# A change to a kernel

A Trainium2 kernel in Tile for eight cores. Each change is traced through the code before it is run; then its result is given, and at the end why.

## The inputs

From the reference program:

~~~python
kernel_name = 'mk_adaln_d1_jaxref_r4_10b095'
~~~

The reference program's inputs, by name, type and shape, before any split over the cores:

~~~text
L0_attn_x: bfloat16 [8, 1024, 512]
L0_attn_w_q: bfloat16 [512, 512]
L0_attn_b_q: bfloat16 [512]
L0_attn_w_k: bfloat16 [512, 512]
L0_attn_b_k: bfloat16 [512]
L0_attn_w_v: bfloat16 [512, 512]
L0_attn_b_v: bfloat16 [512]
L0_attn_w_o: bfloat16 [512, 512]
L0_attn_b_o: bfloat16 [512]
L0_ffn_gate_w: bfloat16 [32, 512]
L0_ffn_bias_corr: bfloat16 [32]
L0_ffn_up_w: bfloat16 [32, 256, 512]
L0_ffn_down_w: bfloat16 [32, 512, 256]
L0_ffn_shared_up_w: bfloat16 [1024, 512]
L0_ffn_shared_down_w: bfloat16 [512, 1024]
L0_c: bfloat16 [8, 512]
L0_wmod: bfloat16 [512, 3072]
~~~

## The kernel

This version passes the check below.

~~~python
import concourse.bass as bass
import concourse.tile as tile
from concourse import mybir
from concourse.ap import dram_disjoint_views
from concourse.kernels.custom_comms.mesh import (
    MESH_ALLTOALL_FLAT_PATTERN,
    tile_mesh_allgather_device,
    tile_mesh_alltoall_device,
)
from concourse.masks import make_identity
F32 = mybir.dt.float32
F16 = mybir.dt.float16
BF = mybir.dt.bfloat16
I32 = mybir.dt.int32
U32 = mybir.dt.uint32
ALU = mybir.AluOpType
AX = mybir.AxisListType
ACT = mybir.ActivationFunctionType
GRP = [list(range(8))]
D = 512
NT = 8
NEG = -1.0e30
SEC = 1088
ISQ = 1.0 / (32.0**0.5)
EPS = 1e-5
BIG = 1.0e30
def input_shard_spec():
    c8 = ("core_a", "core_b", "hbm")
    return {
        "L0_attn_x": (c8, None, None),
        "L0_c": (c8, None),
        "L0_ffn_up_w": (c8, None, None),
        "L0_ffn_down_w": (c8, None, None),
    }
def kernel(tc, ins, outs):
    nc = tc.nc
    ins = {k: a[:] for k, a in ins.items()}
    out = outs[0][:]
    V, S, G, T, SY = nc.vector, nc.scalar, nc.gpsimd, nc.tensor, nc.sync
    from contextlib import ExitStack
    es = ExitStack()
    es.enter_context(nc.allow_low_precision(reason="exact small integers in fp16"))
    pp = es.enter_context(tc.sbuf_pool(name="pp", bufs=1))
    sm = es.enter_context(tc.sbuf_pool(name="sm", bufs=2))
    dr = es.enter_context(tc.tile_pool(name="dr", bufs=1, space=bass.MemoryType.DRAM))
    psa = es.enter_context(tc.psum_pool(name="psa", bufs=4))
    psb = es.enter_context(tc.psum_pool(name="psb", bufs=3))
    psm = es.enter_context(tc.psum_pool(name="psm", bufs=1))
    def p1t():
        return psa.tile([128, 512], F32, tag="s1", name="s1")
    def p2t():
        return psb.tile([128, 512], F32, tag="s2", name="s2")
    def pav(shape=(128, 512), dt=F32):
        return psm.tile(list(shape), dt, tag="m", name="m")
    def pm(shape=(128, 512), dt=F32):
        return psa.tile(list(shape), dt, tag="s1", name="g1")
    rr = [0]
    def pg(shape=(128, 512), dt=F32):
        rr[0] = (rr[0] + 1) % 8
        k = rr[0]
        if k in (0, 2, 4, 6):
            return psa.tile(list(shape), dt, tag="s1", name="g1")
        if k in (1, 3, 5):
            return psb.tile(list(shape), dt, tag="s2", name="g2")
        return psm.tile(list(shape), dt, tag="m", name="g3")
    ev = [0]
    def evac(dst, src):
        ev[0] += 1
        if ev[0] % 2:
            V.tensor_copy(dst, src)
        else:
            S.copy(dst, src)
    pid_v = V.partition_id()
    es_a = ExitStack()
    pa = es_a.enter_context(tc.sbuf_pool(name="pa", bufs=1))
    rawp = es_a.enter_context(tc.sbuf_pool(name="rawp", bufs=6))
    def raw_a():
        return rawp.tile([128, 2048], BF, tag="raw", name="raw")
    x_sb = pa.tile([128, NT, D], BF, name="x_sb")
    xin = ins["L0_attn_x"][0].rearrange("(t p) d -> p t d", p=128)
    for i in range(0, NT, 2):
        (SY if i % 4 == 0 else S).dma_start(out=x_sb[:, i : i + 2, :], in_=xin[:, i : i + 2, :])
    rows = pa.tile([8, D], BF, name="rows")
    V.memset(rows[:], 0.0)
    S.dma_start(out=rows[3:4, :], in_=ins["L0_c"])
    for r, nm in ((0, "L0_attn_b_q"), (1, "L0_attn_b_k"), (2, "L0_attn_b_v"), (4, "L0_attn_b_o")):
        SY.dma_start(out=rows[r : r + 1, :], in_=ins[nm].unsqueeze(0))
    wmin = ins["L0_wmod"].rearrange("(k p) (m d) -> p m k d", p=128, m=6)
    def ldm(m, q=None):
        t_ = raw_a()
        (q or SY).dma_start(out=t_[:].rearrange("p (k d) -> p k d", k=4), in_=wmin[:, m])
        return t_[:].rearrange("p (k d) -> p k d", k=4)
    def ldw(nm, q):
        t_ = raw_a()
        q.dma_start(out=t_[:].rearrange("p (o i) -> p o i", o=4),
                    in_=ins[nm].rearrange("(o p) i -> p o i", p=128))
        return t_[:].rearrange("p (o i) -> p o i", o=4)
    wm = [ldm(0, S), ldm(1, SY)]
    wq = ldw("L0_attn_w_q", S)
    wk = ldw("L0_attn_w_k", SY)
    wv = ldw("L0_attn_w_v", S)
    wo = ldw("L0_attn_w_o", SY)
    ident = pp.tile([128, 128], F16, name="ident")
    make_identity(nc, ident[:])
    identb = pp.tile([128, 128], BF, name="identb")
    V.tensor_copy(identb[:], ident[:])
    M0 = pa.tile([128, 256], F16, name="M0")
    V.memset(M0[:], 0.5)
    I2 = pp.tile([128, 2, 128], BF, name="I2")
    M2 = pp.tile([128, 2, 128], BF, name="M2")
    M2T = pp.tile([128, 2, 128], BF, name="M2T")
    mfullT = pa.tile([128, 128], BF, name="mfullT")
    V.memset(mfullT[:], 0.0)
    G.affine_select(mfullT[:], mfullT[:], pattern=[[1, 128]], compare_op=ALU.is_ge,
                    fill=NEG, base=0, channel_multiplier=-1)
    mfull = pa.tile([128, 128], BF, name="mfull")
    V.memset(mfull[:], 0.0)
    G.affine_select(mfull[:], mfull[:], pattern=[[-1, 128]], compare_op=ALU.is_ge,
                    fill=NEG, base=0, channel_multiplier=1)
    Qz = pp.tile([128, 8, 1024], F16, tag="Qz", name="Qz")
    Kz = pp.tile([128, 8, 1024], F16, tag="Kz", name="Kz")
    oz = pa.tile([2, 1024], F16, name="oz")
    V.memset(oz[:], 1.0)
    for hf in range(2):
        for t_ in (Qz, Kz):
            G.memset(t_[:, :, hf * 512 : hf * 512 + 512].bitcast(F32), 0.0)
    for v in range(2):
        r = slice(64 * v + 32, 64 * v + 34)
        G.dma_start(out=Kz[r], in_=oz[:].unsqueeze(1).to_broadcast([2, 8, 1024]))
    for src, dst in ((identb, I2), (mfull, M2), (mfullT, M2T)):
        for v in range(2):
            for hf in range(2):
                G.dma_start(out=dst[64 * v : 64 * v + 64, hf, :], in_=src[64 * hf : 64 * hf + 64, :])
    tinc = pp.tile([128, 128], F16, name="tinc")
    V.memset(tinc[:], 1.0)
    ones = pp.tile([128, 128], F16, name="ones")
    V.memset(ones[:], 1.0)
    nhalf = pp.tile([128, NT], F32, name="nhalf")
    V.memset(nhalf[:], -0.5)
    cum = pp.tile([128, 32], F16, name="cum")
    V.memset(cum[:], 0.0)
    send = dr.tile([8, 8, 4, 128], F16, name="send")
    recv = dr.tile([8, 8, 4, 128], F16, name="recv")
    h2all = dr.tile([4, 8, 128, 1024], F16, name="h2all")
    yall = dr.tile([2, 8, 128, 2048], BF, name="yall")
    Vt = pp.tile([128, NT, 16, 33], F16, name="Vt")
    x2 = pp.tile([128, NT, D], F32, name="x2")
    h2T = pp.tile([128, 4, 1024], F16, name="h2T")
    V.memset(Vt[:, :, :, 32:33], 1.0)
    wu = p2t()
    for _ in range(26):
        T.matmul(wu[:, 0:256], lhsT=ident[:], rhs=M0[:], start=True, stop=True)
    xn = pp.tile([128, NT, D], F16, tag="xnh", name="xn")
    hT = pa.tile([128, 4, 1024], F16, name="hT")
    mv = pa.tile([128, NT, 2], F32, name="mv")
    rs = pa.tile([128, NT], F32, name="rs")
    st = pa.tile([128, NT, 6], F32, name="st")
    def ln1(i0, i1):
        for i in range(i0, i1):
            V.bn_stats(st[:, i], x_sb[:, i])
            V.bn_aggr(mv[:, i], st[:, i])
        G.tensor_scalar(rs[:, i0:i1], mv[:, i0:i1, 1], EPS, None, op0=ALU.add)
        G.tensor_tensor(rs[:, i0:i1], rs[:, i0:i1], nhalf[:, i0:i1], op=ALU.pow)
    def xnorm(i0, i1):
        for i in range(i0, i1):
            V.tensor_scalar(xn[:, i], x_sb[:, i], mv[:, i, 0:1], rs[:, i : i + 1],
                            op0=ALU.subtract, op1=ALU.mult)
    ln1(0, 4)
    ln1(4, 8)
    xnorm(0, 4)
    xnorm(4, 8)
    G.affine_select(tinc[:], tinc[:], pattern=[[1, 128]], compare_op=ALU.is_ge,
                    fill=0.0, base=0, channel_multiplier=-1)
    iota32 = pp.tile([128, 32], F32, name="iota32")
    G.iota(iota32[:], pattern=[[1, 32]], base=0, channel_multiplier=0,
           allow_small_or_imprecise_dtypes=True)
    adr2 = pp.tile([128, 32], F32, name="adr2")
    G.iota(adr2[:], pattern=[[512, 8], [4096, 2], [2, 2]], base=0, channel_multiplier=0,
           allow_small_or_imprecise_dtypes=True)
    sval = pp.tile([128, 2], F32, name="sval")
    G.iota(sval[:], pattern=[[1, 2]], base=0, channel_multiplier=2,
           allow_small_or_imprecise_dtypes=True)
    iota256 = pp.tile([64, 256], F16, name="iota256")
    G.iota(iota256[:], pattern=[[1, 256]], base=0, channel_multiplier=0,
           allow_small_or_imprecise_dtypes=True)
    m1 = pp.tile([64, 8, 8], F32, name="m1")
    V.memset(m1[:], 1.0)
    G.affine_select(m1[:], m1[:], pattern=[[8, 8], [0, 8]], compare_op=ALU.is_gt, fill=0.0,
                    base=0, channel_multiplier=-1)
    c7 = pp.tile([64, 8], F32, name="c7")
    V.memset(c7[:], 0.0)
    G.affine_select(c7[:], c7[:], pattern=[[-8, 8]], compare_op=ALU.not_equal, fill=1.0,
                    base=-7, channel_multiplier=1)
    t7 = pp.tile([64, 1], F32, name="t7")
    V.tensor_reduce(t7[:], c7[:], axis=AX.X, op=ALU.add)
    V.tensor_scalar(m1[:].rearrange("p a b -> p (a b)"), m1[:].rearrange("p a b -> p (a b)"), t7[:], None, op0=ALU.mult)
    m2 = pp.tile([64, 64], F32, name="m2")
    V.memset(m2[:], 0.0)
    G.affine_select(m2[:], m2[:], pattern=[[1, 64]], compare_op=ALU.not_equal, fill=1.0,
                    base=-1, channel_multiplier=-1)
    V.memset(m2[:].rearrange("p (c t) -> p c t", c=8)[:, :, 0:1], 0.0)
    V.tensor_tensor(m2[:], m2[:], m1[:].rearrange("p a b -> p (a b)"), op=ALU.add)
    rbi = pp.tile([1, 64], F32, name="rbi")
    G.iota(rbi[:], pattern=[[256, 8], [2048, 4], [1, 2]], base=0, channel_multiplier=0,
           allow_small_or_imprecise_dtypes=True)
    one1 = pp.tile([1, 1], F32, name="one1")
    V.memset(one1[:], 1.0)
    bef = pp.tile([128, 8, 8], F32, name="bef")
    V.memset(bef[:], 1.0)
    G.affine_select(bef[:], bef[:], pattern=[[1, 8], [-1, 8]], compare_op=ALU.is_gt, fill=0.0,
                    base=0, channel_multiplier=0)
    plt = pp.tile([128, 8], F32, name="plt")
    V.tensor_copy(plt[:], bef[:, bass.ds(pid_v, 1), :].rearrange("p a b -> p (a b)"))
    pc = pg((128, 4, 8), BF)
    for k in range(4):
        T.transpose(pc[:, k, :], rows[:, k * 128 : (k + 1) * 128], identb[:8, :8])
    bcol = pp.tile([128, 4, 5], F32, name="bcol")
    V.tensor_copy(bcol[:], pc[:, :, 0:5])
    bqs = pp.tile([128, 4], F32, name="bqs")
    V.tensor_scalar(bqs[:], bcol[:, :, 0], ISQ, None, op0=ALU.mult)
    se = pa.tile([128, 4], F32, name="se")
    S.activation(se[:], bcol[:, :, 3], ACT.Exp, scale=-1.0)
    V.tensor_scalar(se[:], se[:], 1.0, None, op0=ALU.add)
    V.reciprocal(se[:], se[:])
    scol = pa.tile([128, 4], F16, name="scol")
    V.tensor_tensor(scol[:], se[:], bcol[:, :, 3], op=ALU.mult)
    sbc = pa.tile([128, 4, 128], F16, name="sbc")
    V.tensor_copy(sbc[:], scol[:].unsqueeze(2).to_broadcast([128, 4, 128]))
    bvb = pa.tile([128, 4, 128], F16, name="bvb")
    V.tensor_copy(bvb[:], bcol[:, :, 2].unsqueeze(2).to_broadcast([128, 4, 128]))
    modc = pp.tile([128, 4, 4], F32, name="modc")
    def modcol(m, slot, w, one):
        p = pg((128, 4))
        for db in range(4):
            for k in range(4):
                T.matmul(p[:, db : db + 1], lhsT=w[:, k, db * 128 : (db + 1) * 128],
                         rhs=scol[:, k : k + 1], start=(k == 0), stop=(k == 3))
        V.tensor_scalar(modc[:, slot], p[:], 1.0 if one else 0.0, None, op0=ALU.add)
    modcol(0, 0, wm[0], False)
    modcol(1, 1, wm[1], True)
    def hT_blk(hf, db):
        p = pg((128, 512), F16)
        for q in range(4):
            T.transpose(p[:, q * 128 : (q + 1) * 128],
                        xn[:, hf * 4 + q, db * 128 : (db + 1) * 128], ident[:])
        o = hT[:, db, hf * 512 : hf * 512 + 512]
        if db % 2:
            V.tensor_scalar(o, p[:], modc[:, 1, db : db + 1], modc[:, 0, db : db + 1],
                            op0=ALU.mult, op1=ALU.add)
        else:
            S.activation(o, p[:], ACT.Identity, bias=modc[:, 0, db : db + 1],
                         scale=modc[:, 1, db : db + 1])
    def wtrans(w, dst, kb, idt):
        p = pg((128, 512), w.dtype)
        for ob in range(4):
            T.transpose(p[:, ob * 128 : (ob + 1) * 128], w[:, ob, kb * 128 : (kb + 1) * 128], idt[:])
        evac(dst[:, kb], p[:])
    wqT = pa.tile([128, 4, D], BF, name="wqT")
    wkT = pa.tile([128, 4, D], BF, name="wkT")
    wvT = pa.tile([128, 4, D], BF, name="wvT")
    woT = pp.tile([128, 4, D], F16, name="woT")
    for kb in range(4):
        wtrans(wq, wqT, kb, identb)
    for kb in range(4):
        wtrans(wk, wkT, kb, identb)
    for db in range(4):
        hT_blk(0, db)
    qps = {}
    def qk_blk(hf, which, ot):
        w, dst, sc, bias = ((wqT, Qz, ISQ, bqs[:]), (wkT, Kz, 1.0, bcol[:, :, 1]))[which]
        if ot == 0:
            qps[which] = pa.tile([128, 4, 512], F16, tag="qp", name="qp", bufs=2)
        qp = qps[which]
        p = pg()
        for k in range(4):
            T.matmul(p[:], lhsT=w[:, k, ot * 128 : (ot + 1) * 128],
                     rhs=hT[:, k, hf * 512 : hf * 512 + 512], start=(k == 0), stop=(k == 3))
        if ot % 2:
            V.tensor_scalar(qp[:, ot], p[:], sc, bias[:, ot : ot + 1], op0=ALU.mult, op1=ALU.add)
        else:
            S.activation(qp[:, ot], p[:], ACT.Identity, bias=bias[:, ot : ot + 1], scale=sc)
        if ot == 3:
            for r in range(4):
                (SY if r % 2 else G).dma_start(
                    out=dst[64 * (r % 2) : 64 * (r % 2) + 32, r // 2 :: 2, hf * 512 : hf * 512 + 512],
                    in_=qp[32 * r : 32 * r + 32, :, :])
    def v_blk(blk):
        p = pg()
        for k in range(4):
            T.matmul(p[:], lhsT=hT[:, k, blk * 128 : (blk + 1) * 128], rhs=wvT[:, k],
                     start=(k == 0), stop=(k == 3))
        evac(Vt[:, blk, :, 0:32], p[:].rearrange("p (h d) -> p h d", h=16))
    for ot in range(4):
        qk_blk(0, 0, ot)
    for ot in range(4):
        qk_blk(0, 1, ot)
    early = [lambda kb=kb: wtrans(wv, wvT, kb, identb) for kb in range(4)]
    early += [lambda b=b: v_blk(b) for b in range(4)]
    gac = pp.tile([128, 2, 4], F32, name="gac")
    sbr = pp.tile([128, D], F16, name="sbr")
    cbr = pp.tile([128, D], F16, name="cbr")
    gb = pp.tile([128, D], F32, name="gb")
    wos = pa.tile([128, 4, D], F16, name="wos")
    bcorr = pa.tile([128, 32], BF, name="bcorr")
    gw = pa.tile([32, D], BF, name="gw")
    xbias = pa.tile([128, D], F32, name="xbias")
    biasf = pp.tile([128, 32], F32, name="biasf")
    gT = pp.tile([128, 4, 32], BF, name="gT")
    rowb = pp.tile([64, 1], F32, name="rowb")
    SY.dma_start(out=bcorr[:], in_=ins["L0_ffn_bias_corr"].partition_broadcast(128))
    SY.dma_start(out=gw[:], in_=ins["L0_ffn_gate_w"])
    def clamp_col(m, slot, w):
        p = pg((128, 4))
        for db in range(4):
            for k in range(4):
                T.matmul(p[:, db : db + 1], lhsT=w[:, k, db * 128 : (db + 1) * 128],
                         rhs=scol[:, k : k + 1], start=(k == 0), stop=(k == 3))
        a = sm.tile([128, 4], F32, tag="sgn", name="sgn")
        V.tensor_scalar(a[:], p[:], 0.0, None, op0=ALU.is_ge)
        V.tensor_scalar(a[:], a[:], 2.0, -1.0, op0=ALU.mult, op1=ALU.add)
        V.tensor_tensor(gac[:, slot], p[:], a[:], op=ALU.mult)
        V.scalar_tensor_tensor(gac[:, slot], gac[:, slot], 0.25, a[:], op0=ALU.max, op1=ALU.mult)
    def row_of(col, p, start, stop):
        c_ = sm.tile([128, 4, 128], F16, tag="cbc", name="cbc")
        V.tensor_copy(c_[:], col.unsqueeze(2).to_broadcast([128, 4, 128]))
        for b in range(4):
            T.matmul(p[:, b * 128 : (b + 1) * 128], lhsT=c_[:, b], rhs=ident[:], start=start, stop=start or (stop and b == 3))
    wml = {}
    def j_ga():
        clamp_col(2, 0, wml[2])
        for ob in range(4):
            V.tensor_scalar(wos[:, ob], wo[:, ob], gac[:, 0, ob : ob + 1], None, op0=ALU.mult)
    def j_xb():
        gbo = sm.tile([128, 4], F32, tag="gbo", name="gbo")
        V.tensor_tensor(gbo[:], gac[:, 0], bcol[:, :, 4], op=ALU.mult)
        p = pg()
        for k in range(4):
            T.matmul(p[:], lhsT=bvb[:, k], rhs=woT[:, k], start=(k == 0), stop=False)
        row_of(gbo[:], p, False, True)
        V.tensor_copy(xbias[:], p[:])
        for i in range(NT):
            G.tensor_tensor(x2[:, i], x_sb[:, i], xbias[:], op=ALU.add)
    def j_row(col, dst):
        p = pg()
        row_of(col, p, True, True)
        evac(dst, p[:])
    def j_gate():
        V.tensor_copy(biasf[:], bcorr[:])
        p = pg((128, 4, 32), BF)
        for k in range(4):
            T.transpose(p[:, k, :], gw[:, k * 128 : (k + 1) * 128], identb[:32, :32])
        V.tensor_copy(gT[:], p[:])
        p = pg((64, 1))
        T.matmul(p[:], lhsT=rbi[:], rhs=one1[:], start=True, stop=True)
        V.tensor_copy(rowb[:], p[:])
    def j_ld(m):
        wml[m] = ldm(m)
    j_ld(2)
    j_ld(3)
    h2t_ = [None]
    def j_h2t():
        h2t_[0] = pp.tile([128, NT, D], F16, tag="xnh", name="h2t")
    jobs = [j_ga] + [lambda kb=kb: wtrans(wos, woT, kb, ident) for kb in range(4)] + [j_xb]
    jobs += [lambda db=db: hT_blk(1, db) for db in range(4)] + [j_h2t]
    jobs += [lambda ot=ot: qk_blk(1, 1, ot) for ot in range(4)]
    jobs += [lambda: modcol(3, 2, wml[3], False), lambda: j_ld(4), lambda: modcol(4, 3, wml[4], True),
             lambda: j_row(modc[:, 2], sbr[:]), lambda: j_row(modc[:, 3], cbr[:]), j_gate]
    jobs += [lambda ot=ot: qk_blk(1, 0, ot) for ot in range(4)]
    jobs += [lambda b=b: v_blk(b) for b in range(4, 8)]
    jobs += [lambda: j_ld(5), lambda: clamp_col(5, 1, wml[5]), lambda: j_row(gac[:, 1], gb[:])]
    late = {}
    def open_late():
        es_a.close()
        pw = es.enter_context(tc.sbuf_pool(name="pw", bufs=1))
        late["suT"] = pw.tile([128, 4, 1024], BF, name="suT")
        late["sdT"] = pw.tile([128, 8, 512], BF, name="sdT")
        late["euT"] = pw.tile([128, 4, 4, 256], BF, name="euT")
        late["edT"] = pw.tile([128, 4, 2, 512], BF, name="edT")
        r2 = pw.tile([128, 4, 2048], BF, name="rawt2")
        pr = es_b.enter_context(tc.sbuf_pool(name="pr", bufs=1))
        r1 = pr.tile([128, 4, 2048], BF, name="rawt1")
        late["raws"] = [r1[:, n] for n in range(4)] + [r2[:, n] for n in range(4)]
    es_b = ExitStack()
    rsrc = []
    for h in range(2):
        rsrc.append((ins["L0_ffn_up_w"][2 * h : 2 * h + 2].flatten().rearrange("(o p i) -> p o i", p=128, i=512), 4))
        rsrc.append((ins["L0_ffn_down_w"][2 * h : 2 * h + 2].flatten().rearrange("(o p i) -> p o i", p=128, i=256), 8))
    for h in range(2):
        rsrc.append((ins["L0_ffn_shared_up_w"][h * 512 : h * 512 + 512, :].rearrange("(o p) i -> p o i", p=128), 4))
    for h in range(2):
        rsrc.append((ins["L0_ffn_shared_down_w"][:, h * 512 : h * 512 + 512].rearrange("(o p) i -> p o i", p=128), 4))
    def load_raw(n):
        src, o = rsrc[n]
        SY.dma_start(out=late["raws"][n].rearrange("p (o i) -> p o i", o=o), in_=src)
    def wjob(n, kb):
        w = late["raws"][n].rearrange("p (o i) -> p o i", o=rsrc[n][1])
        euT, edT, suT, sdT = (late[k] for k in ("euT", "edT", "suT", "sdT"))
        if n >= 6 and kb == 0:
            for ob in range(4):
                V.tensor_scalar(w[:, ob], w[:, ob], gac[:, 1, ob : ob + 1], None, op0=ALU.mult)
        p = pg((128, 512), BF)
        for ob in range(4):
            if n in (1, 3):
                src = w[:, (kb // 2) * 4 + ob, (kb % 2) * 128 : (kb % 2) * 128 + 128]
            else:
                src = w[:, ob, kb * 128 : kb * 128 + 128]
            T.transpose(p[:, ob * 128 : (ob + 1) * 128], src, identb[:])
        if n in (0, 2):
            evac(euT[:, n : n + 2, kb, :], p[:].rearrange("p (j h) -> p j h", j=2))
        elif n in (1, 3):
            evac(edT[:, n - 1 + kb // 2, kb % 2, :], p[:])
        elif n in (4, 5):
            evac(suT[:, kb, (n - 4) * 512 : (n - 4) * 512 + 512], p[:])
        else:
            evac(sdT[:, (n - 6) * 4 + kb, :], p[:])
    mxs = {}
    def pass1(n):
        if n >= 64:
            return
        i, u = units[n]
        if u == 0:
            mxs[i] = sm.tile([128, 2, 2, 8], F32, tag="mx", name="mx", bufs=3)
        w_all = (i + 1) * 128
        nch = (w_all + 511) // 512
        for c in range(nch):
            w = min(512, w_all - 512 * c)
            last = c == nch - 1
            for v in range(2):
                r = slice(64 * v, 64 * v + 64)
                ss = p1t()
                T.matmul(ss[:, :w], lhsT=Qz[r, u, i * 128 : (i + 1) * 128],
                         rhs=Kz[r, u, c * 512 : c * 512 + w], start=True, stop=not last)
                yield
                if last:
                    for hf in range(2):
                        o = w - 128 + 64 * hf
                        T.matmul(ss[:, o:w], lhsT=I2[r, hf], rhs=M2[r, hf, 64 * hf :],
                                 start=False, stop=(hf == 1))
                V.tensor_reduce(mxs[i][:, c, v, u : u + 1], ss[:, :w], axis=AX.X, op=ALU.max)
                yield
        if u == 7:
            maxfin(i)
    def maxfin(i):
        mx = mxs[i]
        if i >= 4:
            V.tensor_tensor(mx[:, 0], mx[:, 0], mx[:, 1], op=ALU.max)
        hl = sm.tile([128, 2, 2, 8], F16, tag="hl", name="hl")
        V.tensor_scalar(hl[:, :, 0, :], mx[:, 0], -1.0, None, op0=ALU.mult)
        V.scalar_tensor_tensor(hl[:, :, 1, :], mx[:, 0], -1.0, hl[:, :, 0, :],
                               op0=ALU.mult, op1=ALU.subtract)
        p = pm((32, 128), F16)
        T.transpose(p[:], hl[:].rearrange("p a b c -> p (a b c)"), ident[:])
        mT = sm.tile([32, 128], F16, tag="mT", name="mT")
        V.tensor_copy(mT[:], p[:])
        for v in range(2):
            SY.dma_start(out=Qz[64 * v + 32 : 64 * v + 34, :, i * 128 : (i + 1) * 128],
                         in_=mT[v * 16 : v * 16 + 16, :])
    def pass2(n):
        i, u = units[n]
        P = Ps[n] = pp.tile([128, 2, 1024], F16, tag="P", name="P", bufs=4)
        nb = i + 1
        for c in range(0, nb, 4):
            cn = min(4, nb - c)
            for v in (1, 0):
                r = slice(64 * v, 64 * v + 64)
                ss = p2t()
                for b in range(cn):
                    kb = c + b
                    T.matmul(ss[:, b * 128 : (b + 1) * 128], lhsT=Kz[r, u, kb * 128 : (kb + 1) * 128],
                             rhs=Qz[r, u, i * 128 : (i + 1) * 128], start=True, stop=(kb != i))
                yield
                if c + cn > i:
                    b = i - c
                    for hf in (1, 0):
                        T.matmul(ss[:, b * 128 : b * 128 + 64 + 64 * hf], lhsT=I2[r, hf],
                                 rhs=M2T[r, hf, : 64 + 64 * hf], start=False, stop=(hf == 0))
                S.activation(P[:, v, c * 128 : (c + cn) * 128], ss[:, : cn * 128], ACT.Exp)
                yield
    ons = {}
    ots = {}
    dump = [None]
    def av(i, u, P):
        if u % 4 == 0:
            full = pav((128, 512))
            ots[i] = full[:, 0:264].rearrange("p (h d) -> p h d", h=8)
            dump[0] = full[:, 264:512]
        if u == 0:
            ons[i] = sm.tile([128, 512], F16, tag="on", name="on")
        o = ots[i]
        for v in range(2):
            hh = (2 * u + v) % 8
            for kb in range(i + 1):
                T.matmul(o[:, hh, :], lhsT=P[:, v, kb * 128 : (kb + 1) * 128],
                         rhs=Vt[:, kb, 2 * u + v, :], start=(kb == 0), stop=(kb == i))
        if u % 4 == 3:
            half = u // 4
            rc = sm.tile([128, 8], F32, tag="rc", name="rc")
            V.reciprocal(rc[:], o[:, :, 32])
            V.tensor_tensor(
                ons[i][:, half * 256 : half * 256 + 256].rearrange("p (h d) -> p h d", h=8),
                o[:, :, 0:32], rc[:].unsqueeze(2).to_broadcast([128, 8, 32]), op=ALU.mult)
    e_all = pp.tile([128, NT, 32], F32, name="e_all")
    xns = {}
    def epilogue(i):
        on = ons[i]
        p = pm((128, 4, 128), F16)
        for k in range(4):
            T.transpose(p[:, k, :], on[:, k * 128 : (k + 1) * 128], ident[:])
        oT = sm.tile([128, 4, 128], F16, tag="oT", name="oT")
        S.copy(oT[:], p[:])
        p = pm()
        for k in range(4):
            T.matmul(p[:], lhsT=oT[:, k], rhs=woT[:, k], start=(k == 0), stop=(k == 3))
        V.tensor_tensor(x2[:, i], p[:], x2[:, i], op=ALU.add)
        st2 = sm.tile([128, 6], F32, tag="st2", name="st2")
        mv2 = sm.tile([128, 2], F32, tag="mv2", name="mv2")
        rs2 = sm.tile([128, 1], F32, tag="rs2", name="rs2")
        V.bn_stats(st2[:], x2[:, i])
        V.bn_aggr(mv2[:], st2[:])
        G.tensor_scalar(rs2[:], mv2[:, 1:2], EPS, None, op0=ALU.add)
        G.tensor_tensor(rs2[:], rs2[:], nhalf[:, 0:1], op=ALU.pow)
        xn2 = sm.tile([128, 512], F16, tag="xn2", name="xn2")
        V.tensor_scalar(xn2[:], x2[:, i], mv2[:, 0:1], rs2[:], op0=ALU.subtract, op1=ALU.mult)
        xns[i] = xn2
        E = V if i == 7 else G
        E.tensor_tensor(h2t_[0][:, i], xn2[:], cbr[:], op=ALU.mult)
        E.tensor_tensor(h2t_[0][:, i], h2t_[0][:, i], sbr[:], op=ALU.add)
        if i % 2 == 1:
            ii = i // 2
            tile_mesh_allgather_device(
                tc, h2all[ii], h2t_[0][:, i - 1 : i + 1].rearrange("p a d -> p (a d)"),
                "R p f -> S R p f", replica_groups=GRP, stream="h2")
    def epilogue2(i):
        xn2 = xns[i]
        p = pm((128, 4, 128), F16)
        for k in range(4):
            T.transpose(p[:, k, :], xn2[:, k * 128 : (k + 1) * 128], ident[:])
        for k in range(4):
            S.activation(h2T[:, k, i * 128 : (i + 1) * 128], p[:, k, :], ACT.Identity,
                         bias=modc[:, 2, k : k + 1], scale=modc[:, 3, k : k + 1])
        p = pm((128, 32))
        for k in range(4):
            T.matmul(p[:], lhsT=h2T[:, k, i * 128 : (i + 1) * 128], rhs=gT[:, k], start=(k == 0), stop=(k == 3))
        S.activation(e_all[:, i], p[:], ACT.Exp, scale=-1.0)
    sc_all = pp.tile([128, NT, 32], F32, name="sc_all")
    sel = pp.tile([128, NT, 32], F16, name="sel")
    mk_all = pp.tile([128, NT, 36], F32, name="mk_all")
    m4_all = pp.tile([128, NT, 8], F32, name="m4_all")
    pos_all = pp.tile([128, NT, 32], F32, name="pos_all")
    def routing(i0, i1):
        n = i1 - i0
        e = e_all[:, i0:i1]
        sc = sc_all[:, i0:i1]
        V.tensor_scalar(e, e, 1.0, None, op0=ALU.add)
        V.reciprocal(sc, e)
        s2 = sm.tile([128, n, 32], F32, tag="s2", name="s2")
        V.tensor_tensor(s2[:], sc, biasf[:].unsqueeze(1).to_broadcast([128, n, 32]), op=ALU.add)
        g4 = s2[:].rearrange("p n (g a b) -> p (n g) a b", g=8, a=2)
        mxp = sm.tile([128, n * 8, 2], F32, tag="mxp", name="mxp")
        mnp = sm.tile([128, n * 8, 2], F32, tag="mnp", name="mnp")
        V.tensor_tensor(mxp[:], g4[:, :, :, 0], g4[:, :, :, 1], op=ALU.max)
        V.tensor_tensor(mnp[:], g4[:, :, :, 0], g4[:, :, :, 1], op=ALU.min)
        t1 = sm.tile([128, n * 8], F32, tag="t1", name="t1")
        t2 = sm.tile([128, n * 8], F32, tag="t2", name="t2")
        t3 = sm.tile([128, n * 8], F32, tag="t3", name="t3")
        gs = sm.tile([128, n, 12], F32, tag="gs", name="gs")
        V.tensor_tensor(t1[:], mxp[:, :, 0], mxp[:, :, 1], op=ALU.min)
        V.tensor_tensor(t2[:], mnp[:, :, 0], mnp[:, :, 1], op=ALU.max)
        V.tensor_tensor(t3[:], mxp[:, :, 0], mxp[:, :, 1], op=ALU.max)
        V.tensor_tensor(t1[:], t1[:], t2[:], op=ALU.max)
        V.memset(gs[:, :, 8:12], -BIG)
        V.tensor_tensor(gs[:, :, 0:8], t1[:].rearrange("p (n g) -> p n g", n=n),
                        t3[:].rearrange("p (n g) -> p n g", n=n), op=ALU.add)
        g8 = sm.tile([128, n, 8], F32, tag="g8", name="g8")
        gm = sm.tile([128, n, 12], F32, tag="gm", name="gm")
        for t in range(n):
            V.max(g8[:, t], gs[:, t, 0:8])
        V.memset(g8[:, :, 4:8], -BIG)
        for t in range(n):
            V.match_replace(gm[:, t], in_to_replace=g8[:, t], in_values=gs[:, t], imm_value=BIG)
        gk = sm.tile([128, n, 8], F32, tag="gk", name="gk")
        V.tensor_scalar(gk[:], gm[:, :, 0:8], BIG, None, op0=ALU.is_equal)
        mk = mk_all[:, i0:i1]
        V.memset(mk[:, :, 32:36], -BIG)
        V.tensor_tensor(mk[:, :, 0:32].rearrange("p n (g a) -> p n g a", g=8),
                        s2[:].rearrange("p n (g a) -> p n g a", g=8),
                        gk[:].unsqueeze(3).to_broadcast([128, n, 8, 4]), op=ALU.mult)
        m8 = m4_all[:, i0:i1]
        m8s = sm.tile([128, n, 8], F32, tag="m8s", name="m8s")
        mr = sm.tile([128, n, 36], F32, tag="mr", name="mr")
        for t in range(n):
            V.max(m8[:, t], mk[:, t, 0:32])
        V.tensor_copy(m8s[:, :, 0:4], m8[:, :, 0:4])
        V.memset(m8s[:, :, 4:8], -BIG)
        for t in range(n):
            V.match_replace(mr[:, t], in_to_replace=m8s[:, t], in_values=mk[:, t], imm_value=BIG)
        V.tensor_scalar(sel[:, i0:i1], mr[:, :, 0:32], BIG, None, op0=ALU.is_equal)
        for t in range(n):
            p = pm((32, 128))
            T.matmul(p[:], lhsT=sel[:, i0 + t], rhs=tinc[:], start=True, stop=False)
            T.matmul(p[:], lhsT=cum[:], rhs=ones[:], start=False, stop=True)
            pT = sm.tile([32, 128], F16, tag="pT", name="pT")
            S.copy(pT[:], p[:])
            SY.dma_start(out=send[:, i0 + t], in_=pT[:])
            p = pm((128, 32))
            T.matmul(p[:], lhsT=tinc[:], rhs=sel[:, i0 + t], start=True, stop=False)
            T.matmul(p[:], lhsT=ones[:], rhs=cum[:], start=False, stop=True)
            S.copy(pos_all[:, i0 + t], p[:])
            G.tensor_tensor(cum[:], cum[:], sel[:, i0 + t], op=ALU.add)
    units = [(i, u) for i in range(NT) for u in range(8)]
    LOOK = 14
    for n in range(LOOK):
        for _ in pass1(n):
            pass
        for _ in range(2):
            if early:
                early.pop(0)()
    deferred = {}
    def defer(n, fn):
        deferred.setdefault(n, []).append(fn)
    def after_av(n):
        i, u = units[n]
        if u == 7:
            defer(n + 3, lambda: epilogue(i))
            defer(n + 4, lambda: epilogue2(i))
            if i == 2:
                defer(n + 6, lambda: routing(0, 3))
            if i == 5:
                defer(n + 6, lambda: routing(3, 6))
            if i >= 6:
                defer(n + 6, lambda: routing(i, i + 1))
    Ps = {}
    lo = [0]
    HEAT = 0
    for n in range(64 + 3):
        g2 = pass2(n) if n < 64 else iter(())
        g1 = pass1(n + LOOK)
        live = [g1, g2]
        while live:
            for g in list(live):
                if next(g, "end") == "end":
                    live.remove(g)
        if n >= 3 and n % 2 == 1:
            for m in (n - 3, n - 2):
                av(*units[m], Ps.pop(m))
                for _ in range(HEAT):
                    T.matmul(dump[0], lhsT=identb[:], rhs=woT[:, 0, 0:248], start=True, stop=True)
                after_av(m)
        for fn in deferred.pop(n, []):
            fn()
        if jobs:
            for _ in range(3):
                if jobs:
                    jobs.pop(0)()
            if not jobs:
                open_late()
                lo[0] = n + 1
        elif (n - lo[0]) % 4 == 3 and (n - lo[0]) // 4 < 8:
            load_raw((n - lo[0]) // 4)
    for n in sorted(deferred):
        for fn in deferred[n]:
            fn()
    tile_mesh_alltoall_device(tc, recv[:].rearrange("c t j p -> (c t j p)"), send[:].rearrange("o t j p -> (o t j p)"),
                              MESH_ALLTOALL_FLAT_PATTERN,
                              sizes={"S": 8}, replica_groups=GRP, stream="tab")
    cntb = pp.tile([128, 32], F32, name="cntb")
    p = pg((128, 32))
    T.matmul(p[:], lhsT=ones[:], rhs=cum[:], start=True, stop=True)
    V.tensor_copy(cntb[:], p[:])
    call = pp.tile([128, 8, 32], F32, name="call")
    tile_mesh_allgather_device(tc, call[:], cntb[:], "R p f -> S p R f", replica_groups=GRP, stream="cnt")
    for n in (0, 1, 2, 3):
        for kb in range(4):
            wjob(n, kb)
    es_b.close()
    pc_ = es.enter_context(tc.sbuf_pool(name="pc", bufs=2))
    CL = pc_.tile([64, 4, 128], F16, name="CL", bufs=1)
    SY.dma_start(out=CL[:], in_=recv[:].rearrange("c t j p -> (c t) j p"))
    le = pc_.tile([64, 4], F32, name="le", bufs=1)
    V.tensor_copy(le[:], CL[:, :, 127])
    p = pg((64, 2, 4))
    T.matmul(p[:, 0], lhsT=m1[:].rearrange("p a b -> p (a b)"), rhs=le[:], start=True, stop=True)
    T.matmul(p[:, 1], lhsT=m2[:], rhs=le[:], start=True, stop=True)
    gst = pc_.tile([64, 2, 4], F32, name="gst", bufs=1)
    V.tensor_copy(gst[:], p[:])
    gen = pc_.tile([64, 4], F32, name="gen", bufs=1)
    V.tensor_tensor(gen[:], gst[:, 0], le[:], op=ALU.add)
    GA = pc_.tile([64, 4, 129], F32, name="GA", bufs=1)
    V.tensor_tensor(GA[:, :, 0:128], CL[:], gst[:, 0].unsqueeze(2).to_broadcast([64, 4, 128]), op=ALU.add)
    V.tensor_copy(GA[:, :, 128:129], rowb[:].unsqueeze(1).to_broadcast([64, 4, 1]))
    rowu = pc_.tile([128, 4, 2], U32, name="rowu", bufs=1)
    h2rows = h2all[:].rearrange("a r p (b d) -> (a r p b) d", b=2)
    for j in range(4):
        oh = pc_.tile([64, 256], F32, tag="oh", name="oh")
        V.tensor_scalar(oh[:], iota256[:], gst[:, 1, j : j + 1], None, op0=ALU.is_ge)
        V.scalar_tensor_tensor(oh[:], iota256[:], gen[:, j : j + 1], oh[:], op0=ALU.is_lt, op1=ALU.mult)
        for hf in range(2):
            p = pg((128, 129))
            T.matmul(p[:], lhsT=oh[:].rearrange("p (s b) -> p b s", b=2)[:, hf], rhs=GA[:, j], start=True, stop=True)
            w_ = pc_.tile([128, 128], F32, tag="w_", name="w_")
            wi = pc_.tile([128, 1], F32, tag="wi", name="wi")
            V.tensor_scalar(w_[:], p[:, 0:128], sval[:, hf : hf + 1], None, op0=ALU.is_le, op1=ALU.add, accum_out=wi[:])
            V.scalar_tensor_tensor(rowu[:, j, hf : hf + 1], wi[:], 2.0, p[:, 128:129], op0=ALU.mult, op1=ALU.add)
    euT, edT = late["euT"], late["edT"]
    yrows = yall[:].rearrange("a r p (b d) -> (a r p b) d", b=4)
    for jj in range(2):
        ye = pp.tile([128, 2, 1024], F16, tag="P", name="ye", bufs=4)[:].bitcast(BF).rearrange("p a (b d) -> p (a b) d", b=2)
        for jl in range(2):
            j = 2 * jj + jl
            xeT = pc_.tile([128, 4, 256], F16, tag="xeT", name="xeT")
            for hf in range(2):
                xe = pc_.tile([128, 512], F16, tag="xe", name="xe", bufs=4)
                G.indirect_dma_start(
                    out=xe[:], out_offset=None, in_=h2rows,
                    in_offset=bass.IndirectOffsetOnAxis(ap=rowu[:, j, hf : hf + 1], axis=0),
                    bounds_check=8191, oob_is_err=False)
                p = pg((128, 4, 128), F16)
                for k in range(4):
                    T.transpose(p[:, k], xe[:, k * 128 : (k + 1) * 128], ident[:])
                evac(xeT[:, :, hf * 128 : hf * 128 + 128], p[:])
            p = pg((128, 2, 256))
            for hb in range(2):
                for k in range(4):
                    T.matmul(p[:, hb], lhsT=euT[:, j, k, hb * 128 : hb * 128 + 128], rhs=xeT[:, k],
                             start=(k == 0), stop=(k == 3))
            er = pc_.tile([128, 2, 256], F16, tag="er", name="er")
            S.activation(er[:], p[:], ACT.Relu)
            hd = pc_.tile([128, 2, 256], BF, tag="hd", name="hd")
            V.tensor_tensor(hd[:], er[:], er[:], op=ALU.mult)
            for hf in range(2):
                p = pg()
                for hb in range(2):
                    T.matmul(p[:], lhsT=hd[:, hb, hf * 128 : hf * 128 + 128], rhs=edT[:, j, hb],
                             start=(hb == 0), stop=(hb == 1))
                evac(ye[:, jl * 2 + hf], p[:])
        tile_mesh_allgather_device(tc, yall[jj], ye.rearrange("p a d -> p (a d)"),
                                   "R p f -> S R p f", replica_groups=GRP, stream="y")
    base = pc_.tile([128, 32], F32, name="base", bufs=1)
    cm = pc_.tile([128, 32, 8], F32, name="cm", bufs=1)
    V.tensor_tensor(cm[:], call[:].rearrange("p c e -> p e c"),
                    plt[:].unsqueeze(1).to_broadcast([128, 32, 8]), op=ALU.mult)
    V.tensor_reduce(base[:], cm[:], axis=AX.X, op=ALU.add)
    yrow = pc_.tile([128, NT, 4], U32, name="yrow", bufs=1)
    wz = pc_.tile([128, NT, 4], F32, name="wz", bufs=1)
    x8 = pc_.tile([128, NT, 8], U32, name="x8", bufs=1)
    for t in range(NT):
        V.max_index(x8[:, t], in_max=m4_all[:, t], in_values=mk_all[:, t, 0:32])
    ek = pc_.tile([128, NT, 4], F32, name="ek", bufs=1)
    V.tensor_copy(ek[:], x8[:, :, 0:4])
    gp = pc_.tile([128, NT, 32], F32, name="gp", bufs=1)
    V.scalar_tensor_tensor(gp[:], pos_all[:], -1.0, base[:].unsqueeze(1).to_broadcast([128, NT, 32]),
                           op0=ALU.add, op1=ALU.add)
    gv = pc_.tile([128, NT, 32], F32, name="gv", bufs=1)
    V.tensor_scalar(gv[:], gp[:], 256.0, None, op0=ALU.is_lt)
    gi = pc_.tile([128, NT, 32], I32, name="gi", bufs=1)
    gf = pc_.tile([128, NT, 32], F32, name="gf", bufs=1)
    V.tensor_copy(gi[:], gp[:])
    V.tensor_scalar(gi[:], gi[:], 1, None, op0=ALU.bitwise_and)
    V.tensor_copy(gf[:], gi[:])
    V.scalar_tensor_tensor(gp[:], gp[:], 2.0, gf[:], op0=ALU.mult, op1=ALU.subtract)
    V.tensor_tensor(gp[:], gp[:], adr2[:].unsqueeze(1).to_broadcast([128, NT, 32]), op=ALU.add)
    V.tensor_tensor(gp[:], gp[:], gv[:], op=ALU.mult)
    V.tensor_tensor(gv[:], gv[:], sc_all[:], op=ALU.mult)
    for i0 in (0, 4):
        oh4 = pc_.tile([128, 4, 4, 32], F16, tag="oh4", name="oh4", bufs=1)
        V.tensor_tensor(oh4[:], iota32[:].unsqueeze(1).unsqueeze(1).to_broadcast([128, 4, 4, 32]),
                        ek[:, i0 : i0 + 4].unsqueeze(3).to_broadcast([128, 4, 4, 32]), op=ALU.is_equal)
        t5 = pc_.tile([128, 4, 4, 32], F32, tag="t5", name="t5", bufs=1)
        yr = pc_.tile([128, 4, 4], F32, tag="yr", name="yr")
        V.tensor_tensor(t5[:], oh4[:], gp[:, i0 : i0 + 4].unsqueeze(2).to_broadcast([128, 4, 4, 32]), op=ALU.mult)
        V.tensor_reduce(yr[:], t5[:], axis=AX.X, op=ALU.add)
        V.tensor_copy(yrow[:, i0 : i0 + 4], yr[:])
        V.tensor_tensor(t5[:], oh4[:], gv[:, i0 : i0 + 4].unsqueeze(2).to_broadcast([128, 4, 4, 32]), op=ALU.mult)
        V.tensor_reduce(wz[:, i0 : i0 + 4], t5[:], axis=AX.X, op=ALU.add)
        V.tensor_tensor(t5[:], oh4[:], sc_all[:, i0 : i0 + 4].unsqueeze(2).to_broadcast([128, 4, 4, 32]), op=ALU.mult)
        ws = pc_.tile([128, 4], F32, tag="ws", name="ws")
        V.tensor_reduce(ws[:], t5[:], axis=AX.XY, op=ALU.add)
        V.tensor_scalar(ws[:], ws[:], 1e-20, None, op0=ALU.add)
        V.reciprocal(ws[:], ws[:])
        V.tensor_scalar(ws[:], ws[:], 2.5, None, op0=ALU.mult)
        V.tensor_tensor(wz[:, i0 : i0 + 4], wz[:, i0 : i0 + 4], ws[:].unsqueeze(2).to_broadcast([128, 4, 4]), op=ALU.mult)
    suT, sdT = late["suT"], late["sdT"]
    for n in (4, 5, 6, 7):
        for kb in range(4):
            wjob(n, kb)
    hid = pp.tile([128, 8, 1024], F16, tag="Qz", name="hid")
    def shared_up(hc, hf):
        p = pg()
        for k in range(4):
            T.matmul(p[:], lhsT=suT[:, k, hc * 128 : (hc + 1) * 128], rhs=h2T[:, k, hf * 512 : hf * 512 + 512],
                     start=(k == 0), stop=(k == 3))
        r = pc_.tile([128, 512], F16, tag="shr", name="shr")
        S.activation(r[:], p[:], ACT.Relu)
        V.tensor_tensor(hid[:, hc, hf * 512 : hf * 512 + 512], r[:], r[:], op=ALU.mult)
    def shared_down(i):
        p = pg()
        for k in range(8):
            T.matmul(p[:], lhsT=hid[:, k, i * 128 : (i + 1) * 128], rhs=sdT[:, k], start=(k == 0), stop=(k == 7))
        V.tensor_tensor(x2[:, i], p[:], x2[:, i], op=ALU.add)
    for hf in range(2):
        for hc in range(8):
            shared_up(hc, hf)
        for i in range(hf * 4, hf * 4 + 4):
            shared_down(i)
    for ii in range(4):
        ot = pc_.tile([128, 2, 512], BF, tag="ot", name="ot")
        for a in range(2):
            i = 2 * ii + a
            p = pg()
            yt = pp.tile([128, 2, 1024], F16, tag="P", name="yt", bufs=4)[:].bitcast(BF).rearrange("p a (b d) -> p (a b) d", b=2)
            for k in range(4):
                yg = yt[:, k]
                G.indirect_dma_start(
                    out=yg, out_offset=None, in_=yrows,
                    in_offset=bass.IndirectOffsetOnAxis(ap=yrow[:, i, k : k + 1], axis=0),
                    bounds_check=8191, oob_is_err=False)
                dg = pc_.tile([128, 128], F16, tag="dg", name="dg", bufs=4)
                V.tensor_scalar(dg[:], ident[:], wz[:, i, k : k + 1], None, op0=ALU.mult)
                T.matmul(p[:], lhsT=dg[:], rhs=yg, start=(k == 0), stop=(k == 3))
            t6 = pc_.tile([128, 512], F32, tag="t6", name="t6")
            V.tensor_tensor(t6[:], p[:], gb[:], op=ALU.mult)
            V.tensor_tensor(ot[:, a], t6[:], x2[:, i], op=ALU.add)
        og_ = pp.tile([128, 8, 1024], F16, tag="Qz" if ii % 2 else "Kz", name="og")
        og = og_[:].bitcast(BF)
        tile_mesh_allgather_device(tc, og, ot[:].rearrange("p a d -> p (a d)"),
                                   "R p f -> S p R f", replica_groups=GRP, stream="o")
        for a in range(2):
            i = 2 * ii + a
            (SY if a else S).dma_start(out=out[:, i * 128 : (i + 1) * 128, :].rearrange("r p d -> p r d"),
                         in_=og[:, :, a * 512 : (a + 1) * 512])
    es.close()
~~~

## The check

Each version is built for the chip and then run in the instruction-level simulator with its race detector on. The run must end, and the outputs must be finite and agree with the reference within bounds. A version can fail by a data race, a semaphore race, a deadlock, NaN or inf, wrong values, a read of memory that it has not written, or a refusal by the build. The simulator fills memory that was never written with NaN and refuses most reads of bytes that still belong to an earlier tile. Tile gives a tile its slot at its first write; tiles of one tag take their slots in the order in which the code first writes them, while other ready work may be reordered; a deadlock over slots is found when the kernel is built.

## Change 1, to the kernel above

~~~diff
--- before.py
+++ after.py
@@ -7,7 +7,10 @@
     tile_mesh_allgather_device,
     tile_mesh_alltoall_device,
 )
+from concourse.kernels.custom_comms.operand import get_peer_info
+from concourse.libnrt import PhysicalAddress
 from concourse.masks import make_identity
+from concourse.replica_groups import logical_to_physical_core_id
 F32 = mybir.dt.float32
 F16 = mybir.dt.float16
 BF = mybir.dt.bfloat16
@@ -371,16 +374,17 @@
     late = {}
     def open_late():
         es_a.close()
-        pw = es.enter_context(tc.sbuf_pool(name="pw", bufs=1))
+        pw = es_w.enter_context(tc.sbuf_pool(name="pw", bufs=1, reuse_waits="tile"))
         late["suT"] = pw.tile([128, 4, 1024], BF, name="suT")
         late["sdT"] = pw.tile([128, 8, 512], BF, name="sdT")
         late["euT"] = pw.tile([128, 4, 4, 256], BF, name="euT")
         late["edT"] = pw.tile([128, 4, 2, 512], BF, name="edT")
         r2 = pw.tile([128, 4, 2048], BF, name="rawt2")
-        pr = es_b.enter_context(tc.sbuf_pool(name="pr", bufs=1))
+        pr = es_b.enter_context(tc.sbuf_pool(name="pr", bufs=1, reuse_waits="tile"))
         r1 = pr.tile([128, 4, 2048], BF, name="rawt1")
         late["raws"] = [r1[:, n] for n in range(4)] + [r2[:, n] for n in range(4)]
     es_b = ExitStack()
+    es_w = ExitStack()
     rsrc = []
     for h in range(2):
         rsrc.append((ins["L0_ffn_up_w"][2 * h : 2 * h + 2].flatten().rearrange("(o p i) -> p o i", p=128, i=512), 4))
@@ -673,7 +677,7 @@
         for kb in range(4):
             wjob(n, kb)
     es_b.close()
-    pc_ = es.enter_context(tc.sbuf_pool(name="pc", bufs=2))
+    pc_ = es.enter_context(tc.sbuf_pool(name="pc", bufs=2, side="right", reuse_waits="tile"))
     CL = pc_.tile([64, 4, 128], F16, name="CL", bufs=1)
     SY.dma_start(out=CL[:], in_=recv[:].rearrange("c t j p -> (c t) j p"))
     le = pc_.tile([64, 4], F32, name="le", bufs=1)
@@ -802,30 +806,47 @@
             shared_up(hc, hf)
         for i in range(hf * 4, hf * 4 + 4):
             shared_down(i)
-    for ii in range(4):
-        ot = pc_.tile([128, 2, 512], BF, tag="ot", name="ot")
-        for a in range(2):
-            i = 2 * ii + a
-            p = pg()
-            yt = pp.tile([128, 2, 1024], F16, tag="P", name="yt", bufs=4)[:].bitcast(BF).rearrange("p a (b d) -> p (a b) d", b=2)
-            for k in range(4):
-                yg = yt[:, k]
-                G.indirect_dma_start(
-                    out=yg, out_offset=None, in_=yrows,
-                    in_offset=bass.IndirectOffsetOnAxis(ap=yrow[:, i, k : k + 1], axis=0),
-                    bounds_check=8191, oob_is_err=False)
-                dg = pc_.tile([128, 128], F16, tag="dg", name="dg", bufs=4)
-                V.tensor_scalar(dg[:], ident[:], wz[:, i, k : k + 1], None, op0=ALU.mult)
-                T.matmul(p[:], lhsT=dg[:], rhs=yg, start=(k == 0), stop=(k == 3))
-            t6 = pc_.tile([128, 512], F32, tag="t6", name="t6")
-            V.tensor_tensor(t6[:], p[:], gb[:], op=ALU.mult)
-            V.tensor_tensor(ot[:, a], t6[:], x2[:, i], op=ALU.add)
-        og_ = pp.tile([128, 8, 1024], F16, tag="Qz" if ii % 2 else "Kz", name="og")
-        og = og_[:].bitcast(BF)
-        tile_mesh_allgather_device(tc, og, ot[:].rearrange("p a d -> p (a d)"),
-                                   "R p f -> S p R f", replica_groups=GRP, stream="o")
-        for a in range(2):
-            i = 2 * ii + a
-            (SY if a else S).dma_start(out=out[:, i * 128 : (i + 1) * 128, :].rearrange("r p d -> p r d"),
-                         in_=og[:, :, a * 512 : (a + 1) * 512])
+    es_w.close()
+    pog = es.enter_context(tc.sbuf_pool(name="pog", bufs=1, reuse_waits="tile"))
+    ogs = [pp.tile([128, 8, 1024], F16, tag="Kz", name="og")[:].bitcast(BF)[:, 0:7]]
+    ogs += [pog.tile([128, 7, 1024], BF, name=f"og{k}")[:] for k in range(3)]
+    def routed(i, ot):
+        p = pg()
+        yt = pp.tile([128, 2, 1024], F16, tag="P", name="yt", bufs=4)[:].bitcast(BF).rearrange("p a (b d) -> p (a b) d", b=2)
+        for k in range(4):
+            yg = yt[:, k]
+            G.indirect_dma_start(
+                out=yg, out_offset=None, in_=yrows,
+                in_offset=bass.IndirectOffsetOnAxis(ap=yrow[:, i, k : k + 1], axis=0),
+                bounds_check=8191, oob_is_err=False)
+            dg = pc_.tile([128, 128], F16, tag="dg", name="dg", bufs=4)
+            V.tensor_scalar(dg[:], ident[:], wz[:, i, k : k + 1], None, op0=ALU.mult)
+            T.matmul(p[:], lhsT=dg[:], rhs=yg, start=(k == 0), stop=(k == 3))
+        t6 = pc_.tile([128, 512], F32, tag="t6", name="t6")
+        V.tensor_tensor(t6[:], p[:], gb[:], op=ALU.mult)
+        V.tensor_tensor(ot, t6[:], x2[:, i], op=ALU.add)
+    with tc.collective(replica_groups=GRP, shared_outs=ogs, sems=4) as cc:
+        for ii in range(4):
+            ot = pc_.tile([128, 2, 512], BF, tag="ot", name="ot", bufs=2)
+            og = ogs[ii]
+            for a in range(2):
+                routed(2 * ii + a, ot[:, a])
+            for arm in tc.SwitchCoreId([mybir.EngineType.Pool, mybir.EngineType.SP], n=256):
+                node = arm.node_id_4
+                r = arm.logical % 8
+                cores = [PhysicalAddress.from_phys(logical_to_physical_core_id(arm.logical - r + q, node), node_id=node)
+                         for q in range(8)]
+                if r:
+                    peer = get_peer_info(arm.pa, cores[0])
+                    cc.remote_dma(og[:, r - 1], ot[:].rearrange("p a d -> p (a d)"), remote_sem=cc.sems[ii],
+                                  pid=peer.peer_pid, routing_id=peer.peer_routing_id, dma_engine_mask=peer.peer_dma_mask)
+                else:
+                    cc.wait_entry_barrier(synchronizes=[og])
+                    n_inc = sum(bin(get_peer_info(c, cores[0]).peer_dma_mask).count("1") for c in cores[1:])
+                    cc.wait_inc(cc.sems[ii], n_inc, acquire=[og])
+                    SY.dma_start(out=out[0, ii * 256 : ii * 256 + 256, :].rearrange("(a p) d -> p a d", p=128), in_=ot[:])
+                    for a in range(2):
+                        i = 2 * ii + a
+                        SY.dma_start(out=out[1:, i * 128 : (i + 1) * 128, :].rearrange("r p d -> p r d"),
+                                     in_=og[:, :, a * 512 : (a + 1) * 512])
     es.close()
~~~

### Trace

1. Hunks in order.
 - Imports: `get_peer_info`, `PhysicalAddress` and `logical_to_physical_core_id`, used only in the tail.
 - `open_late`: pool `pw` moves from `es` to a new `es_w`; `pw` and `pr` get `reuse_waits="tile"`. Shapes do not change.
 - `es_w = ExitStack()` is added after `es_b`.
 - `pc_`: `side="right", reuse_waits="tile"`.
 - Tail: `es_w.close()`, pool `pog`, four landing buffers `ogs` (one of tag `Kz`, three in `pog`). Four allgathers of stream "o" are removed. In their place stands one `tc.collective` with `sems=4`, a switch on core id per `ii`, a `remote_dma` from cores with `r != 0`, and a wait plus stores to `out` on the core with `r == 0`.

2. Name order. `open_late` reads `es_w` as a closure variable. It is called from the main `for n in range(64 + 3)` loop, well after `es_w = ExitStack()` runs. The same holds for `es_b`. The call happens once: it sits in `if not jobs` inside `if jobs`, and `jobs` is empty afterwards. Closed.

3. Pool nesting. Question: does closing `pw` break stack order? On the left stand `pp`, `sm`, then `pw`, then `pr`. `es_b.close()` removes `pr`, and `pc_` is then opened on the right. At `es_w.close()` the topmost left pool is `pw`. Had `pc_` stayed on the left it would sit above `pw`; `side="right"` removes that. `pog` then opens on the left, and `es.close()` unwinds `pog`, `pc_`, `sm`, `pp` in reverse. Closed.

4. Space of `pog`. Each of its three tiles is [128, 7, 1024] BF, 14336 bytes per partition, so 43008. `pw` held `suT` 4·1024·2 = 8192, `sdT` 8·512·2 = 8192, `euT` 4·4·256·2 = 8192, `edT` 4·2·512·2 = 8192 and `rawt2` 4·2048·2 = 16384: 49152. The new pool fits in what the closed one left. `pc_` has the same tiles and coexists with `pp`, `sm` and `pw` as before; being on the right changes addresses, not the sum. Its `ot` had `bufs=2` by default and still has 2. Closed.

5. Reads of `pw` data after the close. `suT` and `sdT` are last read in `shared_up` and `shared_down`, traced before `es_w.close()`. `euT` and `edT` are last read in the `jj` loop, earlier still; `rawt2` is last read by `wjob(7, 3)`. No line after the close names them. Landing in that space must wait for those matmuls; the pool's release on reuse supplies that wait locally. Whether a remote write sees it is step 7.

6. The `Kz` landing tile. `pp.tile([128, 8, 1024], F16, tag="Kz")` has `bufs=1`, the same shape as `Kz` itself. `Kz` is last read by the final `pass2` matmuls, long before the tail, so the slot frees. `bitcast(BF)[:, 0:7]` gives [128, 7, 1024], matching the other three. `Qz` is now held only by `hid`; no later tile asks for it, so no slot cycle arises there.

7. Cross-core order into `og`. Question: can core 3 write `og[:, 2]` on core 0 while core 0 still reads `Kz` or `suT`? The four buffers are declared as `shared_outs=ogs`, and core 0 runs `cc.wait_entry_barrier(synchronizes=[og])`. The senders print no such line; their gate must be inside `cc.remote_dma`, whose body is left out. What is printed is that the destinations are named to the collective at entry. Nothing printed shows an ungated write.

8. Shapes and indices of the send. For r = 1, 4 and 7 the destination is `og[:, 0]`, `og[:, 3]` and `og[:, 6]`, each [128, 1024] BF; the source `ot` rearranged is [128, 1024] BF. Seven senders fill seven disjoint rows, and none is left unwritten. Every `ii` has its own buffer, so no landing buffer is reused and no free-credit from core 0 back to the senders is needed.

9. Semaphore counts. `cc.sems[ii]` is distinct for ii = 0 to 3, so increments of one round cannot satisfy another round's wait. The Trainium skill warns that two DMAs in flight on one semaphore can fill each other's count at an intermediate value. Here seven senders share one semaphore, but the wait is for the total: `n_inc` sums the bits of `peer_dma_mask` over `cores[1:]`, with `get_peer_info(c, cores[0])`. Each sender passes the mask from `get_peer_info(arm.pa, cores[0])`, the same pair provided `arm.pa` is the address that `from_phys` builds for that core. With one increment per engine in the mask, the total is met only when every engine of every sender has posted. `acquire=[og]` ties the reads after it to that wait. Closed as far as the lines go.

10. Reuse of `ot`. With two slots, round 2's first `V.tensor_tensor(ot, ...)` must wait for round 0's readers: the `remote_dma` on cores 1 to 7 and the `SY.dma_start` to `out[0, ...]` on core 0. Both take `ot[:]` as an operand inside the arms, so both are traced accesses. `routed` writes both halves `ot[:, 0]` and `ot[:, 1]` before the switch, so the whole tile is written when read.

11. Stores on core 0. `out[0, ii*256 : ii*256+256, :]` rearranged is [128, 2, 512], matching `ot[:]`; partition p, half a holds token ii·256 + a·128 + p, as `i = 2*ii + a` requires. `out[1:, i*128 : ...]` is [128, 7, 512] and the source `og[:, :, a*512 : ...]` is [128, 7, 512]; slot r−1 becomes row r. For ii = 3 the last rows are 768 to 1023. All rows of `out` on core 0 are covered, without cast. SP issues plain DMAs, a legal use of that queue.

12. Cores 1 to 7 no longer write `out`. The earlier code stored all eight rows on every core. Question: does the check read every core's copy? The printed file has only `input_shard_spec`; nothing states which core's output is compared. If all are read, NaN appears on seven cores. If the replicated result is taken from the first core, it is complete. The deciding line is left out.

13. Deadlock. Core 0 waits for seven sends per round; each sender depends on its own `routed` and the entry barrier, never on a later round of core 0. Gather traffic of stream "y" completes independently. The SP waits on core 0 come after all other work it must issue: `CL` and the weight loads are long past. The engines listed, Pool and SP, cover what the arms issue in print: SP stores explicitly, while the engine of `remote_dma` is not printed. Pool also issues the next round's gathers, which at worst are delayed. No cycle appears.

14. `routed` itself is the old loop body with the `ot` slice as argument. The rotation of `pg`, the `P`-tagged `yt` and `dg` are unchanged, and values per token are the same.

15. Weighing. No printed line breaks space, shape, count or order. The riskiest access is the remote write into `og` over the old `Kz` and `pw` bytes, closed in print by `shared_outs=ogs` and by `cc.wait_inc(cc.sems[ii], n_inc, acquire=[og])`. The main doubt is step 12, output on core 0 only; next is the unprinted gate of step 7, which would give a race. A pass is the likelier forecast.

Verdict before the run: it passes the check (chance of passing: 66 in 100).

### Result

The version passed the check.

## Why change 1 passed

A near version read memory that it had not written, or went out of bounds:

~~~text
concourse.bass_interp.WorkerFailure: Worker process crashed during simulation: 2 (exit code 1), 3 (exit code 1), 4 (exit code 1), 5 (exit code 1), 6 (exit code 1), 7 (exit code 1), 8 (exit code 1)
Worker 2 raised RuntimeError: Attempt to read data for sbuf tensor og_5034 (id: 392) accessed memory that's potentially conflicting with
- Kz_166 (line 124, id: 23)
(The other workers' errors are in this exception's `raised`, and on stderr.)
~~~

From that version to this one:

~~~diff
--- before.py
+++ after.py
@@ -832,5 +832,5 @@
             for a in range(2):
                 routed(2 * ii + a, ot[:, a])
-            for arm in tc.SwitchCoreId([mybir.EngineType.Pool], n=256):
+            for arm in tc.SwitchCoreId([mybir.EngineType.Pool, mybir.EngineType.SP], n=256):
                 node = arm.node_id_4
                 r = arm.logical % 8
@@ -845,8 +845,8 @@
                     n_inc = sum(bin(get_peer_info(c, cores[0]).peer_dma_mask).count("1") for c in cores[1:])
                     cc.wait_inc(cc.sems[ii], n_inc, acquire=[og])
-            S.dma_start(out=out[0, ii * 256 : ii * 256 + 256, :].rearrange("(a p) d -> p a d", p=128), in_=ot[:])
-            for a in range(2):
-                i = 2 * ii + a
-                (SY if a else S).dma_start(out=out[1:, i * 128 : (i + 1) * 128, :].rearrange("r p d -> p r d"),
-                                           in_=og[:, :, a * 512 : (a + 1) * 512])
+                    SY.dma_start(out=out[0, ii * 256 : ii * 256 + 256, :].rearrange("(a p) d -> p a d", p=128), in_=ot[:])
+                    for a in range(2):
+                        i = 2 * ii + a
+                        SY.dma_start(out=out[1:, i * 128 : (i + 1) * 128, :].rearrange("r p d -> p r d"),
+                                     in_=og[:, :, a * 512 : (a + 1) * 512])
     es.close()
~~~

The place most likely to break is the read of `og` on cores where nothing lands. Only cores with `r != 0` send, and always to `cores[0]`, so rows of `og` are written on core 0 alone. In this version the stores `in_=og[:, :, a * 512 : (a + 1) * 512]` stand in the `else` arm, after `cc.wait_inc(cc.sems[ii], n_inc, acquire=[og])`. `wait_inc` itself holds no engine; it makes this core's later reads of `og` wait for the count, and the stores are such reads. Cores 1 to 7 execute no read of `og`.

In the near version the same stores stood after the switch, on every core. An access after the join waits for the largest count of the arms, and the join pads the arms that announced less, so on the senders nothing held these reads until data landed. There the crash names workers 2 to 8; worker 2's message is a read of `og_5034` that conflicts with `Kz_166`. That is the first landing buffer, of tag "Kz", on a core that received nothing: its bytes still belonged to the earlier `Kz`. Workers 2 to 8 are likely the seven senders, counted from 1; worker 1, likely core 0, is absent from the list.

Adding `mybir.EngineType.SP` to the switch goes with moving the `SY` stores inside the arm. The rule, that bytes of an earlier tile may not be read, comes from the check and the message. The pass settles nothing about the chip.

The trace in hindsight. Steps 9 and 11 come nearest: the acquire and core 0's stores. Step 12 noted that cores 1 to 7 store nothing, but treated it only as an output doubt; no step said that those cores hold no valid `og`, so a store there would read old `Kz` bytes. The pass settles that doubt: this check accepts output written by core 0 only. It also shows no race reported for step 7's unprinted sender gate, whose body is left out. Step 13's "Core 0 waits for seven sends per round" is too broad: `wait_inc` holds no engine, and core 0's later accesses of `og`, here the SP stores, wait. Step 15 is wrong that the remote write over the old `Kz` and `pw` bytes is "closed in print" by the `wait_inc` line: an acquire orders core 0's later accesses after the landing, not the landing after earlier reads, and step 7 itself found that gate unprinted. Step 9's one increment per mask bit is a guess from `n_inc`; `remote_dma` is not printed.

To carry over. When an allgather becomes a gather onto one core, check that every read of the landing buffer runs only on the receiving core and after its acquire; on the sending cores the buffer still holds an earlier tile's bytes.
